# A change to a kernel

A Trainium2 kernel in Tile for eight cores. Each change is traced through the code before it is run; then its result is given, and at the end why.

## The inputs

From the reference program:

~~~python
kernel_name = 'mk_adj_preln_d4_adj_r2_f03cf6'
~~~

The reference program's inputs, by name, type and shape, before any split over the cores:

~~~text
x: bfloat16 [4096, 128]
adj: bfloat16 [4096, 4096]
L0_gnn_W: bfloat16 [128, 128]
L0_gnn_b: bfloat16 [128]
L1_gnn_W: bfloat16 [128, 128]
L1_gnn_b: bfloat16 [128]
L2_gnn_weight: bfloat16 [128, 128]
L2_gnn_a_l: bfloat16 [128]
L2_gnn_a_r: bfloat16 [128]
L2_gnn_b: bfloat16 [128]
L3_gnn_gat_W: bfloat16 [3, 128, 128]
L3_gnn_gat_a: bfloat16 [3, 256, 1]
L3_gnn_edge_Wih: bfloat16 [384, 128]
L3_gnn_edge_Whh: bfloat16 [384, 128]
L3_gnn_edge_bih: bfloat16 [384]
L3_gnn_edge_bhh: bfloat16 [384]
L3_gnn_node_Wih: bfloat16 [384, 128]
L3_gnn_node_Whh: bfloat16 [384, 128]
L3_gnn_node_bih: bfloat16 [384]
L3_gnn_node_bhh: bfloat16 [384]
~~~

## The kernel

This version passes the check below. Parts that the changes do not touch are left out, as marked.

~~~python
from concourse import mybir
import concourse.bass as bass
from concourse.kernels.custom_comms.mesh import tile_mesh_allgather_device
A8 = ("core_a", "core_b", "hbm")
BF = mybir.dt.bfloat16
F32 = mybir.dt.float32
I32 = mybir.dt.int32
OP = mybir.AluOpType
AF = mybir.ActivationFunctionType
AX = mybir.AxisListType
G8 = [list(range(8))]
BIG = 2.0 ** 100
SIZES = [3, 3, 3, 2, 3, 3, 3, 2, 3, 3, 2, 2]
STAGE = 3
def input_shard_spec():
    return {"x": (A8, None), "adj": (A8, None)}
def units():
    out, u = [], 0
    for s in SIZES:
        out.append([(u + k, k) for k in range(s)])
        u += s
    return out
def kernel(tc, ins, outs):
    nc = tc.nc
    out = outs[0]
    V, S, P, T = nc.vector, nc.scalar, nc.gpsimd, nc.tensor
    UN = units()
    ET = mybir.EngineType
    with tc.sbuf_pool(name="sb", bufs=1) as sb, tc.psum_pool(name="ps", bufs=1) as pp, \
            tc.manual_schedule(engines={ET.PE, ET.Activation, ET.DVE, ET.SP, ET.Pool}):
        def pA(shape=(128, 512), dtype=F32):
            return pp.tile(list(shape), dtype, tag="A", bufs=4, name="A")
        def pB():
            return pp.tile([128, 2, 512], F32, tag="B", bufs=2, name="B")
        def st(shape, dtype, name, tag=None, bufs=1):
            if tag is None:
                return sb.tile(list(shape), dtype, name=name)
            return sb.tile(list(shape), dtype, tag=tag, bufs=bufs, name=name)
        def mm(o, l, r, start, stop):
            T.matmul(o, l, r, start=start, stop=stop, skip_group_check=True)
        def allgather(dst, src):
            tile_mesh_allgather_device(tc, dst, src, "R p f -> S p R f", replica_groups=G8)
        S.preload_act_table_set("natural_log_exp_and_others")
# ... lines 44 to 46 left out
        adj_src = ins["adj"][:, :].rearrange("(p t) j -> p t j", t=4)
        wn = st((128, 2, 128), BF, "wn")
        nc.scalar.dma_start(out=wn[:, 0, :], in_=ins["L0_gnn_W"][:, :])
        b0 = st((128, 128), BF, "b0")
        nc.scalar.dma_start(out=b0[:], in_=ins["L0_gnn_b"][:].partition_broadcast(128))
        for t in range(4):
            for h in range(2):
                nc.sync.dma_start(
                    out=adj[:, t, h * 2048:(h + 1) * 2048], in_=adj_src[:, t, h * 2048:(h + 1) * 2048])
        nc.sync.dma_start(out=wn[:, 1, :], in_=ins["L1_gnn_W"][:, :])
        ident = st((128, 128), BF, "ident")
        idf = st((128, 128), F32, "idf")
        ones = st((128, 128), BF, "ones")
# ... lines 60 to 63 left out
        V.memset(ones[:], 1.0)
        P.affine_select(out=ident[:], in_=ones[:], pattern=[[-1, 128]], base=0, channel_multiplier=1,
                        compare_op=OP.is_equal, fill=0.0)
        V.memset(onesf[:], 1.0)
        P.affine_select(out=noti[:], in_=ones[:], pattern=[[-1, 128]], base=0, channel_multiplier=1,
                        compare_op=OP.not_equal, fill=0.0)
        P.affine_select(out=idf[:], in_=onesf[:], pattern=[[-1, 128]], base=0, channel_multiplier=1,
                        compare_op=OP.is_equal, fill=0.0)
        P.affine_select(out=tri[:], in_=ones[:], pattern=[[1, 128]], base=0, channel_multiplier=-1,
                        compare_op=OP.is_gt, fill=0.0)
        P.iota(iota[:], pattern=[[1, 128]], base=0, channel_multiplier=0, allow_small_or_imprecise_dtypes=True)
        eps = st((128, 1), F32, "eps")
        V.memset(eps[:], 1e-5)
        zero4 = st((128, 4), BF, "zero4")
        V.memset(zero4[:], 0.0)
# ... lines 79 to 83 left out
        def ln_pair(xs, p, u, rstd):
            for q in range(2):
                V.bn_stats(bst[:, 2 * p + q, :], xs[:, 2 * p + q, :])
            for q in range(2):
                V.bn_aggr(mv[:, 2 * p + q, :], bst[:, 2 * p + q, :])
            sl = slice(2 * p, 2 * p + 2)
            S.activation(out=lnv[:, sl], in_=mv[:, sl, 1], func=AF.Ln, bias=eps[:, 0:1])
            S.activation(out=rstd[:, sl], in_=lnv[:, sl], func=AF.Exp, scale=-0.5)
            for q in range(2):
                V.tensor_scalar(out=u[:, q, :], in0=xs[:, 2 * p + q, :], scalar1=mv[:, 2 * p + q, 0:1], scalar2=0.0,
                                op0=OP.subtract, op1=OP.max)
        def transposed_pair(u, dtype=BF, copy=None):
            ps = pA((128, 2, 128), dtype)
            for q in range(2):
                T.transpose(ps[:, q, :], u[:, q, :], (ident if dtype == BF else idf)[:])
            uT = st((128, 2, 128), dtype, "uT", tag="uT" + ("" if dtype == BF else "f"), bufs=2)
            (copy or S.copy)(uT[:], ps[:])
            return uT
        rs0 = st((128, 4), F32, "rs0")
        sup0 = st((128, 4, 128), F32, "sup0", tag="x2k", bufs=2)
        psw = pA((128, 128), BF)
        T.transpose(psw[:], wn[:, 0, :], ident[:])
# ... lines 106 to 130 left out
        def pass_unit(lhs_t, s, c, table, F, start, stop):
            mm(acc(lhs_t)[:, 0:F], adjT[:, s, c, lhs_t * 128:(lhs_t + 1) * 128], table[:, 0:F], start, stop)
        def chunk(t, h, on_dve=False):
            src = adj[:, t, h * 2048:(h + 1) * 2048]
            if on_dve:
# ... lines 136 to 145 left out
        def degree(t):
            V.scalar_tensor_tensor(out=deg[:, t, 0:1], in0=rsum[:, t, 0:1], scalar=1.0, in1=rsum[:, t, 1:2],
                                   op0=OP.add, op1=OP.add)
            V.tensor_scalar(out=deg[:, t, 1:2], in0=deg[:, t, 0:1], scalar1=1e-30, scalar2=None, op0=OP.max)
        def degree2(t):
            S.activation(out=deg[:, t, 2:3], in_=deg[:, t, 1:2], func=AF.Ln)
            S.activation(out=deg[:, t, 2:3], in_=deg[:, t, 2:3], func=AF.Exp, scale=-0.5)
        def payload0(t):
            V.scalar_tensor_tensor(out=dis[:, t:t + 1], in0=deg[:, t, 0:1], scalar=0.0, in1=deg[:, t, 2:3],
                                   op0=OP.is_gt, op1=OP.mult)
            V.tensor_scalar(out=pay0[:, t, 0:128], in0=sup0[:, t, :], scalar1=dis[:, t:t + 1], scalar2=None, op0=OP.mult)
            V.tensor_copy(pay0[:, t, 128:129], dis[:, t:t + 1])
        def send0(k):
            lo, n = [(0, 2), (2, 1), (3, 1)][k]
            allgather(full0[k][:].rearrange("p r t f -> p r (t f)"), pay0[:, lo:lo + n, :].rearrange("p t f -> p (t f)"))
        def diag0(t):
            mm(acc(t)[:, 0:129], ident[:], pay0[:, t, 0:129], True, False)
        def pass0(ss, ts, stop=False):
            for t in ts:
                for s in ss:
                    for c in range(8):
                        pass_unit(t, s, c, f0(s, c), 129, False, stop and s == ss[-1] and c == 7)
        chunk(0, 0)
        ps = pA((128, 4, 128))
# ... lines 170 to 207 left out
        dg = st((128, 4), F32, "dg")
# ... lines 209 to 222 left out
        gw = st((128, 3, 128), BF, "gw")
# ... lines 224 to 227 left out
        gru_n = st((128, 4, 3, 128), BF, "gru_n")
        brow = st((2, 2, 512), BF, "brow")
# ... lines 230 to 255 left out
        V.tensor_tensor(out=w2l[:], in0=w4[:], in1=w2[:, 128:132], op=OP.subtract)
# ... lines 257 to 263 left out
        V.tensor_scalar(out=d1[:, :, 0], in0=dg[:], scalar1=1.0, scalar2=None, op0=OP.add)
        V.tensor_copy(d1h[:], d1[:, :, 0])
        V.tensor_tensor(out=d1[:, :, 1], in0=d1[:, :, 0], in1=d1h[:], op=OP.subtract)
# ... lines 267 to 269 left out
        def stageA1(p):
            for t in (2 * p, 2 * p + 1):
                V.scalar_tensor_tensor(out=x1[:, t, :], in0=acc(t)[:, 0:128], scalar=dis[:, t:t + 1], in1=x[:, t, :],
                                       op0=OP.mult, op1=OP.add)
            us[p] = st((128, 2, 128), BF, "u", tag="u", bufs=2)
            ln_pair(x1, p, us[p], rs1)
        def stageC1(p):
            uT = transposed_pair(us[p])
            psl[p] = pA((128, 2, 128))
            for q in range(2):
                mm(psl[p][:, q, :], uT[:, q, :], wT[:, 1, :], q == 0, True)
        def stageB1(p):
            for q in range(2):
                t = 2 * p + q
                V.tensor_scalar(out=pay1[:, t, :], in0=psl[p][:, q, :], scalar1=rs1[:, t:t + 1], scalar2=dis[:, t:t + 1],
                                op0=OP.mult, op1=OP.mult)
            allgather(full1[p][:].rearrange("p r t f -> p r (t f)"),
                      pay1[:, 2 * p:2 * p + 2, :].rearrange("p t f -> p (t f)"))
# ... lines 288 to 290 left out
        def flags(g):
            for k in range(3):
                if k >= SIZES[g]:
                    mm(psf[:, g, k, :], ident[:], zero4[:], False, True)
                    continue
                u = UN[g][k][0]
                s, c = u // 8, u % 8
                for t in range(4):
                    mm(psf[:, g, k, t:t + 1], adj4[:, t, c * 128:(c + 1) * 128, s], ones[:, 0:1], first[0], True)
                    first[0] = False
# ... lines 301 to 332 left out
        def pass1(t, s):
            for c in range(8):
                pass_unit(t, s, c, f1(s, c), 128, False, s == 3 and c == 7)
# ... lines 336 to 341 left out
        V.tensor_scalar(out=flag[:], in0=psf, scalar1=0.0, scalar2=None, op0=OP.is_gt)
        fl1 = st((128, 12, 3), BF, "fl1")
        V.tensor_reduce(out=fl1[:], in_=flag[:], axis=AX.X, op=OP.max)
# ... lines 345 to 347 left out
        V.tensor_tensor(out=prev1[:, :, 2], in0=fl1[:, :, 0], in1=fl1[:, :, 1], op=OP.add)
# ... lines 349 to 356 left out
        V.tensor_reduce(out=mean[:], in_=mvs[:, :, 0], axis=AX.X, op=OP.add)
        V.tensor_scalar(out=mean[:], in0=mean[:], scalar1=0.125, scalar2=None, op0=OP.mult)
        dm = st((128, 8), F32, "dm")
        V.tensor_scalar(out=dm[:], in0=mvs[:, :, 0], scalar1=mean[:, 0:1], scalar2=None, op0=OP.subtract)
        V.tensor_tensor(out=dm[:], in0=dm[:], in1=dm[:], op=OP.mult)
        V.tensor_tensor(out=dm[:], in0=dm[:], in1=mvs[:, :, 1], op=OP.add)
        var = st((128, 1), F32, "var")
        V.tensor_reduce(out=var[:], in_=dm[:], axis=AX.X, op=OP.add)
        V.tensor_scalar(out=var[:], in0=var[:], scalar1=512.0 / 4095.0, scalar2=1e-38, op0=OP.mult, op1=OP.max)
        S.activation(out=var[:], in_=var[:], func=AF.Ln)
        S.activation(out=var[:], in_=var[:], func=AF.Exp, scale=0.5)
        V.tensor_scalar(out=var[:], in0=var[:], scalar1=1e-6, scalar2=None, op0=OP.add)
# ... lines 369 to 371 left out
        V.tensor_scalar(out=dgm[:, 0, :], in0=idf[:], scalar1=mean[:, 0:1], scalar2=rstd[:, 0:1], op0=OP.mult, op1=OP.mult)
        V.tensor_scalar(out=dgm[:, 1, :], in0=idf[:], scalar1=rstd[:, 0:1], scalar2=None, op0=OP.mult)
        pos1 = st((128, 12, 3), F32, "pos1")
        V.scalar_tensor_tensor(out=pos1[:], in0=psp[:], scalar=1.0, in1=fl1[:], op0=OP.add, op1=OP.mult)
        V.tensor_scalar(out=pos1[:], in0=pos1[:], scalar1=-1.0, scalar2=None, op0=OP.add)
        npos1 = st((128, 12, 3), F32, "npos1")
        V.tensor_scalar(out=npos1[:], in0=pos1[:], scalar1=-1.0, scalar2=None, op0=OP.mult)
        oh = st((128, 32, 128), BF, "oh")
        def act_onehots(cols, dst):
            oab = st((128, 4, 128), BF, "oab", tag="oab", bufs=2)
            for k, c in enumerate(cols):
                S.activation(out=oab[:, k, :], in_=iota[:], func=AF.Abs, bias=c)
            S.activation(out=dst, in_=oab[:, 0:len(cols), :], func=AF.Relu, scale=-1.0, bias=1.0)
# ... lines 385 to 413 left out
        adjC1 = R1[:, 0:6144].rearrange("p (g i) -> p g i", g=12)
        mskC1 = R1[:, 6144:12288].rearrange("p (g i) -> p g i", g=12)
        def stageA2(p):
            for t in (2 * p, 2 * p + 1):
                V.scalar_tensor_tensor(out=x2[:, t, :], in0=acc(t)[:, 0:128], scalar=dis[:, t:t + 1], in1=mr_bc[:, 1, :],
                                       op0=OP.mult, op1=OP.mult)
            for t in (2 * p, 2 * p + 1):
                V.tensor_tensor(out=x2[:, t, :], in0=x2[:, t, :], in1=x1b[:, t, :], op=OP.add)
            us[p] = st((128, 2, 128), BF, "u", tag="u", bufs=2)
            ln_pair(x2, p, us[p], rs2)
        def stageC2(p):
            uT = transposed_pair(us[p])
            psl[p] = pA((128, 2, 132))
            for q in range(2):
                mm(psl[p][:, q, :], uT[:, q, :], w2[:], q == 0, False)
                mm(psl[p][:, q, 128:132], uT[:, q, :], w2l[:], False, True)
        def stageB2(p):
            for q in range(2):
                t = 2 * p + q
                S.activation(out=ex[:, t, :], in_=psl[p][:, q, 128:132], func=AF.Exp, scale=rs2[:, t:t + 1])
            for q in range(2):
                t = 2 * p + q
                V.tensor_scalar(out=pay2[:, t, 0:128], in0=psl[p][:, q, 0:128], scalar1=rs2[:, t:t + 1],
                                scalar2=ex[:, t, 2:3], op0=OP.mult, op1=OP.mult)
            V.tensor_copy(pay2[:, 2 * p:2 * p + 2, 128:130], ex[:, 2 * p:2 * p + 2, 2:4])
            allgather(full2[p][:].rearrange("p r t f -> p r (t f)"),
                      pay2[:, 2 * p:2 * p + 2, :].rearrange("p t f -> p (t f)"))
        def compact1(g):
            ps = pA()
            for u, k in UN[g]:
                mm(ps[:], oh[:, u, :], adjTu[:, u, :], k == 0, k == SIZES[g] - 1)
            S.copy(adjC1[:, g, :], ps[:])
        for t in range(2):
            pass1(t, 2)
            pass1(t, 3)
        ps2 = pA((128, 12, 4))
        for g in range(12):
            for u, k in UN[g]:
                mm(ps2[:, g, :], oh[:, u, :], flag[:, g, k, :], g == 0 and k == 0, k == SIZES[g] - 1)
        fl2 = st((128, 3, 4, 4), BF, "fl2")
        prev2 = st((128, 3, 4, 4), BF, "prev2")
# ... lines 455 to 457 left out
        V.tensor_tensor(out=prev2[:, :, 2, :], in0=prev2[:, :, 1, :], in1=fl2[:, :, 1, :], op=OP.add)
        V.tensor_tensor(out=prev2[:, :, 3, :], in0=prev2[:, :, 2, :], in1=fl2[:, :, 2, :], op=OP.add)
        pass1(2, 2)
        pass1(2, 3)
        psp2 = pA((128, 48))
        mm(psp2[:], tri[:], fl2[:].rearrange("p a b t -> p (a b t)"), True, False)
        mm(psp2[:], ones[:], prev2[:].rearrange("p a b t -> p (a b t)"), False, True)
        pass1(3, 2)
        pass1(3, 3)
        pos2 = st((128, 12, 4), F32, "pos2")
        npos2 = st((128, 12, 4), F32, "npos2")
        oh2 = st((128, 12, 4, 128), BF, "oh2", tag="oh2")
        def positions2():
            V.scalar_tensor_tensor(out=pos2[:].rearrange("p g t -> p (g t)"), in0=psp2[:], scalar=1.0,
                                   in1=fl2[:].rearrange("p a b t -> p (a b t)"), op0=OP.add, op1=OP.mult)
            V.tensor_scalar(out=pos2[:], in0=pos2[:], scalar1=-1.0, scalar2=None, op0=OP.add)
            V.tensor_scalar(out=npos2[:], in0=pos2[:], scalar1=-1.0, scalar2=None, op0=OP.mult)
        def onehots2(eng, t, gs):
            for g in gs:
                eng.tensor_scalar(out=oh2[:, g, t, :], in0=iota[:], scalar1=pos2[:, g, t:t + 1], scalar2=None, op0=OP.is_equal)
        stageA2(0)
        compact1(0)
# ... lines 480 to 493 left out
        V.tensor_tensor(out=wd[:], in0=ex[:, :, 0], in1=ex[:, :, 3], op=OP.max)
        V.scalar_tensor_tensor(out=wd[:], in0=dg[:], scalar=0.0, in1=wd[:], op0=OP.not_equal, op1=OP.mult)
        wdd = st((128, 4, 128), BF, "wdd")
        gd = st((128, 4, 128), BF, "gd")
        for t in range(4):
            V.tensor_scalar(out=gd[:, t, :], in0=ident[:], scalar1=ex[:, t, 0:1], scalar2=None, op0=OP.mult)
            V.tensor_scalar(out=wdd[:, t, :], in0=ident[:], scalar1=wd[:, t:t + 1], scalar2=None, op0=OP.mult)
        for g in range(5, 7):
            compact1(g)
        psg = pA()
        mm(psg[:], ones[:], gd[:].rearrange("p t f -> p (t f)"), True, True)
        S.copy(gbc[:], psg[:])
        x2b = st((128, 4, 128), F32, "x2b", tag="x2b")
        V.tensor_tensor(out=x2b[:], in0=x2[:], in1=alr[:, 2, :].unsqueeze(1).to_broadcast([128, 4, 128]), op=OP.add)
        ic = st((128, 4), F32, "ic")
        V.reciprocal(ic[:], ex[:, :, 1])
        V.tensor_scalar(out=ic[:], in0=ic[:], scalar1=1e-12, scalar2=None, op0=OP.mult)
        for g in range(7, 12):
            compact1(g)
        onehots2(V, 1, range(12))
        onehots2(V, 2, range(8))
        act_onehots([npos2[:, 8 + k, 2:3] for k in range(4)], oh2[:, 8:12, 2, :])
        adjC2 = st((128, 4, 3, 128), BF, "adjC2")
        mskC2 = st((128, 4, 3, 128), BF, "mskC2")
        def compact2(t):
            ps = pA((128, 3, 128))
            for G in range(3):
                for k in range(4):
                    g = 4 * G + k
                    mm(ps[:, G, :], oh2[:, g, t, :], adjC1[:, g, t * 128:(t + 1) * 128], G == 0 and k == 0, k == 3)
            S.copy(adjC2[:, t, :, :], ps[:])
            V.tensor_scalar(out=mskC2[:, t, :, :], in0=adjC2[:, t, :, :], scalar1=0.0, scalar2=None, op0=OP.is_gt)
        def gather1(table, F, dst):
            per = 512 // F
            for n, g0 in enumerate(range(0, 12, per)):
                gs = list(range(g0, min(g0 + per, 12)))
                ps = pA((128, len(gs), F))
                for g in gs:
                    for u, k in UN[g]:
                        mm(ps[:, g - g0, :], oh[:, u, :], table(u), g == g0 and k == 0, k == SIZES[g] - 1)
                (S.copy if n % 2 == 0 else V.tensor_copy)(dst[:, g0:g0 + len(gs), :], ps[:])
        R2 = st((128, 16384), BF, "R2", tag="adjT")
        hW = R2[:, 0:4608].rearrange("p (t g f) -> p t g f", t=4, g=3)
        hT2 = R2[:, 4608:6144].rearrange("p (g t f) -> p g t f", g=3, t=4)
        h1C = R2[:, 6144:7680].rearrange("p (g f) -> p g f", g=12)
        xb1 = R2[:, 7680:9240].rearrange("p (g f) -> p g f", g=12)
        for t in range(2):
            compact2(t)
        gather1(lambda u: f2(u), 130, xb1)
        for t in range(2, 4):
            compact2(t)
# ... lines 545 to 548 left out
        den = st((128, 4), F32, "den")
        accB = [pB(), pB()]
        for t in range(4):
            mm(acc(t)[:, 0:129], wdd[:, t, :], pay2[:, t, 0:129], True, False)
        def gather2(t):
            ps = pA((128, 3, 130))
            for G in range(3):
                for k in range(4):
                    g = 4 * G + k
                    mm(ps[:, G, :], oh2[:, g, t, :], xb1[:, g, :], G == 0 and k == 0, k == 3)
            V.tensor_copy(ik2[:, t, :], ps[:, :, 129])
            S.copy(xb2[:, t, :, :], ps[:])
            for G in range(3):
                V.scalar_tensor_tensor(out=W2[:, t, G, :], in0=gbc[:, t * 128:(t + 1) * 128], scalar=ik2[:, t, G:G + 1],
                                       in1=mskC2[:, t, G, :], op0=OP.max, op1=OP.mult)
        rs3 = st((128, 4), F32, "rs3")
        h3 = st((128, 4, 128), F32, "h3")
        u3 = st((128, 4, 128), F32, "u3", tag="x1")
        payq = st((128, 4, 6), BF, "payq")
        fullq = st((128, 8, 4, 6), BF, "fullq")
        psqs = {}
        def stageP3(t):
            for G in range(3):
                mm(acc(t)[:, 0:129], W2[:, t, G, :], xb2[:, t, G, 0:129], False, G == 2)
        def stageA3(p):
            sl = slice(2 * p, 2 * p + 2)
            V.tensor_tensor(out=den[:, sl], in0=accB[p][:, :, 128], in1=ic[:, sl], op=OP.max)
            V.reciprocal(den[:, sl], den[:, sl])
            for t in (2 * p, 2 * p + 1):
                V.scalar_tensor_tensor(out=x3[:, t, :], in0=acc(t)[:, 0:128], scalar=den[:, t:t + 1], in1=x2b[:, t, :],
                                       op0=OP.mult, op1=OP.add)
            ln_pair(x3, p, u3[:, sl, :], rs3)
        def stageC3(p):
            uT = transposed_pair(u3[:, 2 * p:2 * p + 2, :], F32)
            psqs[p] = pA((128, 2, 3))
            for q in range(2):
                mm(psqs[p][:, q, :], uT[:, q, :], wa[:, 2:5], q == 0, True)
        def stageB3(p):
            for part in range(2):
                for q in range(2):
                    t = 2 * p + q
                    if part == 0:
                        V.tensor_scalar(out=payq[:, t, 0:3], in0=psqs[p][:, q, :], scalar1=rs3[:, t:t + 1], scalar2=None,
                                        op0=OP.mult)
                    else:
                        V.scalar_tensor_tensor(out=payq[:, t, 3:6], in0=psqs[p][:, q, :], scalar=rs3[:, t:t + 1],
                                               in1=payq[:, t, 0:3], op0=OP.mult, op1=OP.subtract)
        gather2(0)
        gather2(1)
        stageP3(0)
        gather2(2)
        stageP3(1)
        gather2(3)
        stageA3(0)
        stageP3(2)
        stageP3(3)
        stageC3(0)
        stageA3(1)
        stageB3(0)
        stageC3(1)
        stageB3(1)
        allgather(fullq[:].rearrange("p r t f -> p r (t f)"), payq[:].rearrange("p t f -> p (t f)"))
        pay3 = st((128, 4, 128), BF, "pay3")
        for t in range(4):
            V.tensor_scalar(out=h3[:, t, :], in0=u3[:, t, :], scalar1=rs3[:, t:t + 1], scalar2=None, op0=OP.mult)
        S.copy(pay3[:], h3[:])
        full3 = [st((128, 8, 2, 128), BF, "full3", tag="full", bufs=4) for _ in range(2)]
        for k in range(2):
            allgather(full3[k][:].rearrange("p r t f -> p r (t f)"), pay3[:, 2 * k:2 * k + 2, :].rearrange("p t f -> p (t f)"))
        for a in range(2):
            V.tensor_scalar(out=mskC1[:, 6 * a:6 * a + 6, :], in0=adjC1[:, 6 * a:6 * a + 6, :], scalar1=0.0, scalar2=None, op0=OP.is_gt)
        gru = st((128, 4, 3, 128), BF, "gru")
        for k in range(4):
            ps = pA((128, 3, 128), BF)
            for g in range(3):
                T.transpose(ps[:, g, :], gru_n[:, k, g, :], ident[:])
            S.copy(gru[:, k, :, :], ps[:])
            if k % 2 == 1:
                P.tensor_scalar(out=gru[:, k, 2, :], in0=gru[:, k, 2, :], scalar1=0.5, scalar2=None, op0=OP.mult)
        P.tensor_scalar(out=brow[:, :, 384:512], in0=brow[:, :, 384:512], scalar1=0.5, scalar2=None, op0=OP.mult)
        adjR = st((128, 4, 384), BF, "adjR")
        negR = st((128, 4, 384), BF, "negR")
        for t in range(4):
            ps = pA((128, 384), BF)
            for G in range(3):
                T.transpose(ps[:, G * 128:(G + 1) * 128], adjC2[:, t, G, :], ident[:])
            S.copy(adjR[:, t, :], ps[:])
        V.tensor_scalar(out=negR[:], in0=adjR[:], scalar1=0.0, scalar2=-BIG, op0=OP.is_le, op1=OP.mult)
        sel = st((6, 3, 128), BF, "sel")
        for h in range(3):
            V.tensor_tensor(out=sel[:, h, :], in0=ident[0:6, h:h + 1].to_broadcast([6, 128]),
                            in1=ident[0:6, h + 3:h + 4].to_broadcast([6, 128]), op=OP.add)
        ps = pA((128, 512), BF)
        for t in range(4):
            T.transpose(ps[:, t * 128:(t + 1) * 128], pay3[:, t, :], ident[:])
        h3T = st((128, 512), BF, "h3T")
        S.copy(h3T[:], ps[:])
        q1 = st((128, 12, 6), BF, "q1")
        gather1(lambda u: fullq[:, u % 8, u // 8, :], 6, q1)
        pse = pA((128, 4, 6))
        for t in range(4):
            for g in range(12):
                mm(pse[:, t, :], mskC1[:, g, t * 128:(t + 1) * 128], q1[:, g, :], t == 0 and g == 0, g == 11)
        ee = st((128, 4, 3), F32, "ee")
        V.tensor_reduce(out=ee[:], in_=pse[:].rearrange("p t (k h) -> p t h k", k=2), axis=AX.X, op=OP.add)
        el = st((128, 4, 3), F32, "el")
        V.scalar_tensor_tensor(out=el[:], in0=ee[:], scalar=0.2, in1=ee[:], op0=OP.mult, op1=OP.max)
        paye = st((128, 4, 6), BF, "paye")
        V.tensor_copy(paye[:, :, 0:3], el[:])
        V.tensor_tensor(out=paye[:, :, 3:6], in0=el[:], in1=paye[:, :, 0:3], op=OP.subtract)
        fulle = st((128, 8, 4, 6), BF, "fulle")
        allgather(fulle[:].rearrange("p r t f -> p r (t f)"), paye[:].rearrange("p t f -> p (t f)"))
        f3 = lambda u: full3[u // 16][:, u % 8, (u // 8) % 2, :]
        gather1(f3, 128, h1C)
        e1 = st((128, 12, 6), BF, "e1")
        gather1(lambda u: fulle[:, u % 8, u // 8, :], 6, e1)
        eT = st((6, 4, 384), BF, "eT")
        for G in range(3):
            ps = pA((6, 4, 128))
            for k in range(4):
                g = 4 * G + k
                mm(ps[:], e1[:, g, :], oh2[:, g, :, :], k == 0, k == 3)
            (S.copy if G != 1 else V.tensor_copy)(eT[:, :, G * 128:(G + 1) * 128], ps[:])
        Xs, E, WT = {}, {}, {}
        negm = st((128, 12), F32, "negm")
        Z = st((128, 12), F32, "Z")
        esp = pA()
        def scores(n):
            tp, h = n // 3, n % 3
            X = Xs[n] = pB()
            for q in range(2):
                t = 2 * tp + q
                mm(X[:, q, 0:384], ident[:], negR[:, t, :], True, False)
                mm(X[:, q, 0:384], sel[:, h, :], eT[:, t, :], False, True)
        def soft(n):
            X = Xs[n]
            V.tensor_reduce(out=negm[:, 2 * n:2 * n + 2], in_=X[:, :, 0:384], axis=AX.X, op=OP.max, negate=True)
            Et = E[n] = st((128, 2, 384), BF, "Et", tag="Et", bufs=3)
            for q in range(2):
                S.activation(out=Et[:, q, :], in_=X[:, q, 0:384], func=AF.Exp, bias=negm[:, 2 * n + q:2 * n + q + 1],
                             accum_out=Z[:, 2 * n + q:2 * n + q + 1])
        def weigh(n):
            tp = n // 3
            V.reciprocal(Z[:, 2 * n:2 * n + 2], Z[:, 2 * n:2 * n + 2])
            W = st((128, 2, 384), BF, "W", tag="W", bufs=2)
            for q in range(2):
                V.scalar_tensor_tensor(out=W[:, q, :], in0=E[n][:, q, :], scalar=Z[:, 2 * n + q:2 * n + q + 1],
                                       in1=adjR[:, 2 * tp + q, :], op0=OP.mult, op1=OP.mult)
            ps = pA((128, 2, 3, 128), BF)
            for q in range(2):
                for G in range(3):
                    T.transpose(ps[:, q, G, :], W[:, q, G * 128:(G + 1) * 128], ident[:])
            Wt = WT[n] = st((128, 2, 3, 128), BF, "Wt", tag="Wt", bufs=2)
            S.copy(Wt[:], ps[:])
        def combine(n):
            tp, h = n // 3, n % 3
            for q in range(2):
                t = 2 * tp + q
                for G in range(3):
                    mm(esp[:, t * 128:(t + 1) * 128], hW[:, t, G, h * 128:(h + 1) * 128], WT[n][:, q, G, :],
                       n == 0 and q == 0 and G == 0, h == 2 and G == 2)
        def features(G):
            ps = pA((128, 4, 128))
            for k in range(4):
                g = 4 * G + k
                mm(ps[:], h1C[:, g, :], oh2[:, g, :, :], k == 0, k == 3)
            (V.tensor_copy if G == 1 else S.copy)(hT2[:, G, :, :], ps[:])
        def project(t):
            for G in range(3):
                ps = pA((128, 384))
                mm(ps[:], hT2[:, G, t, :], gw[:].rearrange("p h o -> p (h o)"), True, True)
                if (t + G) % 2 == 0:
                    S.activation(out=hW[:, t, G, :], in_=ps[:], func=AF.Copy, scale=1.0 / 3.0)
                else:
                    V.tensor_scalar(out=hW[:, t, G, :], in0=ps[:], scalar1=1.0 / 3.0, scalar2=None, op0=OP.mult)
        grf = gru[:].rearrange("p k g o -> p k (g o)")
        supT = st((128, 512), BF, "supT")
        esT = st((128, 512), BF, "esT")
        dgf = st((128, 4), F32, "dgf")
        V.tensor_scalar(out=dgf[:], in0=dg[:], scalar1=0.5, scalar2=None, op0=OP.mult)
        xe = st((128, 4, 128), F32, "xe", tag="x2k", bufs=2)
        xo = st((128, 4, 128), BF, "xo")
        fullo = [st((128, 8, 256), BF, "fullo", tag="full", bufs=4) for _ in range(2)]
        def support():
            ps = pA()
            for g in range(12):
                mm(ps[:], h1C[:, g, :], adjC1[:, g, :], g == 0, g == 11)
            S.copy(supT[:], ps[:])
        def cell_mm(o, k, inT, t):
            sl = slice(t * 128, (t + 1) * 128)
            mm(o, ones[0:2, :], brow[:, k, :], True, False)
            mm(o[:, 0:256], h3T[:, sl], grf[:, 2 * k + 1, 0:256], False, False)
            mm(o[:, 384:512], h3T[:, sl], grf[:, 2 * k + 1, 256:384], False, False)
            mm(o[:, 0:384], inT[:, sl], grf[:, 2 * k, :], False, True)
        def bc(cols, p):
            return cols[:, 2 * p:2 * p + 2].unsqueeze(2).to_broadcast([128, 2, 128])
        cell = {}
        def pair(name):
            return st((128, 2, 128), F32, name, tag=name)
        def edge1(p):
            rz = st((128, 2, 256), F32, "rze", tag="rze")
            ib = st((128, 2, 256), F32, "ibe", tag="ibe")
            for q in range(2):
                ps = pA()
                cell_mm(ps[:], 0, supT, 2 * p + q)
                S.activation(out=rz[:, q, :], in_=ps[:, 0:256], func=AF.Tanh, scale=0.5)
                S.copy(ib[:, q, :], ps[:, 256:512])
            nn, w = pair("nne"), pair("we")
            P.tensor_tensor(out=nn[:], in0=rz[:, :, 0:128], in1=ib[:, :, 128:256], op=OP.mult)
            P.tensor_tensor(out=nn[:], in0=nn[:], in1=ib[:, :, 128:256], op=OP.add)
            P.tensor_tensor(out=nn[:], in0=nn[:], in1=ib[:, :, 0:128], op=OP.add)
            for q in range(2):
                t = 2 * p + q
                P.tensor_scalar(out=rz[:, q, 128:256], in0=rz[:, q, 128:256], scalar1=1.0, scalar2=dgf[:, t:t + 1],
                                op0=OP.add, op1=OP.mult)
            P.tensor_tensor(out=w[:], in0=rz[:, :, 128:256], in1=h3[:, 2 * p:2 * p + 2, :], op=OP.mult)
            P.tensor_tensor(out=w[:], in0=w[:], in1=x3[:, 2 * p:2 * p + 2, :], op=OP.add)
            cell[0, p] = (rz, nn, w)
        def edge2(p):
            rz, nn, w = cell[0, p]
            S.activation(out=nn[:], in_=nn[:], func=AF.Tanh)
            P.tensor_tensor(out=rz[:, :, 0:128], in0=bc(dg, p), in1=rz[:, :, 128:256], op=OP.subtract)
            P.tensor_tensor(out=nn[:], in0=rz[:, :, 0:128], in1=nn[:], op=OP.mult)
            P.tensor_tensor(out=xe[:, 2 * p:2 * p + 2, :], in0=w[:], in1=nn[:], op=OP.add)
        def node1(p):
            (S.copy if p == 0 else V.tensor_copy)(esT[:, p * 256:p * 256 + 256], esp[:, p * 256:p * 256 + 256])
            ps = pB()
            rz = st((128, 2, 256), F32, "rzn", tag="rzn")
            for q in range(2):
                cell_mm(ps[:, q, :], 1, esT, 2 * p + q)
            S.activation(out=rz[:], in_=ps[:, :, 0:256], func=AF.Tanh, scale=0.5)
            nn, w = pair("nnn"), pair("wn")
            V.scalar_tensor_tensor(out=nn[:], in0=rz[:, :, 0:128], scalar=1.0, in1=ps[:, :, 384:512], op0=OP.add, op1=OP.mult)
            V.tensor_tensor(out=nn[:], in0=nn[:], in1=ps[:, :, 256:384], op=OP.add)
            S.activation(out=nn[:], in_=nn[:], func=AF.Tanh)
            V.scalar_tensor_tensor(out=rz[:, :, 128:256], in0=rz[:, :, 128:256], scalar=1.0, in1=bc(dgf, p), op0=OP.add, op1=OP.mult)
            V.tensor_tensor(out=w[:], in0=rz[:, :, 128:256], in1=h3[:, 2 * p:2 * p + 2, :], op=OP.mult)
            V.tensor_tensor(out=w[:], in0=w[:], in1=xe[:, 2 * p:2 * p + 2, :], op=OP.add)
            V.tensor_tensor(out=rz[:, :, 0:128], in0=bc(dg, p), in1=rz[:, :, 128:256], op=OP.subtract)
            V.tensor_tensor(out=nn[:], in0=rz[:, :, 0:128], in1=nn[:], op=OP.mult)
            V.tensor_tensor(out=xo[:, 2 * p:2 * p + 2, :], in0=w[:], in1=nn[:], op=OP.add)
            allgather(fullo[p][:], xo[:, 2 * p:2 * p + 2, :].rearrange("p t f -> p (t f)"))
            nc.sync.dma_start(
                out=out[:, :].rearrange("(r p t) f -> p r t f", r=8, p=128)[:, :, 2 * p:2 * p + 2, :],
                in_=fullo[p][:].rearrange("p r (t f) -> p r t f", t=2))
        scores(0)
        scores(1)
        soft(0)
        for G in range(3):
            features(G)
        soft(1)
        project(0)
        project(1)
        weigh(0)
        scores(2)
        soft(2)
        support()
        weigh(1)
        combine(0)
        scores(3)
        soft(3)
        edge1(0)
        combine(1)
        weigh(2)
        scores(4)
        soft(4)
        project(2)
        project(3)
        combine(2)
        edge2(0)
        weigh(3)
        edge1(1)
        node1(0)
        scores(5)
        soft(5)
        combine(3)
        weigh(4)
        combine(4)
        edge2(1)
        weigh(5)
        combine(5)
        node1(1)
~~~

## The check

Each version is built for the chip and then run in the instruction-level simulator with its race detector on. The run must end, and the outputs must be finite and agree with the reference within bounds. A version can fail by a data race, a semaphore race, a deadlock, NaN or inf, wrong values, a read of memory that it has not written, or a refusal by the build. The simulator fills memory that was never written with NaN and refuses most reads of bytes that still belong to an earlier tile. Tile gives a tile its slot at its first write; tiles of one tag take their slots in the order in which the code first writes them, while other ready work may be reordered; a deadlock over slots is found when the kernel is built.

## Change 1, to the kernel above

~~~diff
--- before.py
+++ after.py
@@ -11,7 +11,6 @@
 G8 = [list(range(8))]
 BIG = 2.0 ** 100
 SIZES = [3, 3, 3, 2, 3, 3, 3, 2, 3, 3, 2, 2]
-STAGE = 3
 def input_shard_spec():
     return {"x": (A8, None), "adj": (A8, None)}
 def units():
@@ -513,6 +512,14 @@
         onehots2(V, 1, range(12))
         onehots2(V, 2, range(8))
         act_onehots([npos2[:, 8 + k, 2:3] for k in range(4)], oh2[:, 8:12, 2, :])
+        for a in range(2):
+            V.tensor_scalar(out=mskC1[:, 6 * a:6 * a + 6, :], in0=adjC1[:, 6 * a:6 * a + 6, :], scalar1=0.0, scalar2=None,
+                            op0=OP.is_gt)
+        sel = st((36, 6, 3), BF, "sel")
+        id36 = ident[0:36, 0:36].rearrange("p (a k h) -> p a k h", a=6, k=2)
+        V.tensor_tensor(out=sel[:], in0=id36[:, :, 0, :], in1=id36[:, :, 1, :], op=OP.add)
+        dgf = st((128, 4), F32, "dgf")
+        V.tensor_scalar(out=dgf[:], in0=dg[:], scalar1=0.5, scalar2=None, op0=OP.mult)
         adjC2 = st((128, 4, 3, 128), BF, "adjC2")
         mskC2 = st((128, 4, 3, 128), BF, "mskC2")
         def compact2(t):
@@ -533,8 +540,9 @@
                         mm(ps[:, g - g0, :], oh[:, u, :], table(u), g == g0 and k == 0, k == SIZES[g] - 1)
                 (S.copy if n % 2 == 0 else V.tensor_copy)(dst[:, g0:g0 + len(gs), :], ps[:])
         R2 = st((128, 16384), BF, "R2", tag="adjT")
-        hW = R2[:, 0:4608].rearrange("p (t g f) -> p t g f", t=4, g=3)
-        hT2 = R2[:, 4608:6144].rearrange("p (g t f) -> p g t f", g=3, t=4)
+        h2 = R2[:, 0:1536].rearrange("p (t g f) -> p t g f", t=4, g=3)
+        AT = R2[:, 1536:3072].rearrange("p (a h i) -> p a h i", a=2, h=3)
+        dzn = R2[:, 3072:3584].rearrange("p (a q i) -> p a q i", a=2, q=2)
         h1C = R2[:, 6144:7680].rearrange("p (g f) -> p g f", g=12)
         xb1 = R2[:, 7680:9240].rearrange("p (g f) -> p g f", g=12)
         for t in range(2):
@@ -593,55 +601,63 @@
                     else:
                         V.scalar_tensor_tensor(out=payq[:, t, 3:6], in0=psqs[p][:, q, :], scalar=rs3[:, t:t + 1],
                                                in1=payq[:, t, 0:3], op0=OP.mult, op1=OP.subtract)
+        gru = st((128, 4, 3, 128), BF, "gru")
+        adjR = st((128, 4, 384), BF, "adjR")
+        negR = st((128, 4, 384), BF, "negR")
+        h3T = st((128, 512), BF, "h3T")
+        pay3 = st((128, 4, 128), BF, "pay3")
+        full3 = [st((128, 8, 2, 128), BF, "full3", tag="full", bufs=4) for _ in range(2)]
+        def gru_weights(k):
+            ps = pA((128, 3, 128), BF)
+            for g in range(3):
+                T.transpose(ps[:, g, :], gru_n[:, k, g, :], ident[:])
+            S.copy(gru[:, k, :, :], ps[:])
+        def row_major(t):
+            ps = pA((128, 384), BF)
+            for G in range(3):
+                T.transpose(ps[:, G * 128:(G + 1) * 128], adjC2[:, t, G, :], ident[:])
+            S.copy(adjR[:, t, :], ps[:])
+        def send3(p):
+            for t in (2 * p, 2 * p + 1):
+                S.activation(out=pay3[:, t, :], in_=u3[:, t, :], func=AF.Copy, scale=rs3[:, t:t + 1])
+        def gather3(p):
+            allgather(full3[p][:].rearrange("p r t f -> p r (t f)"), pay3[:, 2 * p:2 * p + 2, :].rearrange("p t f -> p (t f)"))
         gather2(0)
         gather2(1)
         stageP3(0)
         gather2(2)
         stageP3(1)
         gather2(3)
-        stageA3(0)
+        gru_weights(0)
         stageP3(2)
         stageP3(3)
+        gru_weights(1)
+        stageA3(0)
+        send3(0)
+        gather3(0)
         stageC3(0)
+        row_major(0)
+        row_major(1)
         stageA3(1)
+        send3(1)
         stageB3(0)
         stageC3(1)
+        gru_weights(2)
         stageB3(1)
         allgather(fullq[:].rearrange("p r t f -> p r (t f)"), payq[:].rearrange("p t f -> p (t f)"))
-        pay3 = st((128, 4, 128), BF, "pay3")
-        for t in range(4):
-            V.tensor_scalar(out=h3[:, t, :], in0=u3[:, t, :], scalar1=rs3[:, t:t + 1], scalar2=None, op0=OP.mult)
-        S.copy(pay3[:], h3[:])
-        full3 = [st((128, 8, 2, 128), BF, "full3", tag="full", bufs=4) for _ in range(2)]
-        for k in range(2):
-            allgather(full3[k][:].rearrange("p r t f -> p r (t f)"), pay3[:, 2 * k:2 * k + 2, :].rearrange("p t f -> p (t f)"))
-        for a in range(2):
-            V.tensor_scalar(out=mskC1[:, 6 * a:6 * a + 6, :], in0=adjC1[:, 6 * a:6 * a + 6, :], scalar1=0.0, scalar2=None, op0=OP.is_gt)
-        gru = st((128, 4, 3, 128), BF, "gru")
-        for k in range(4):
-            ps = pA((128, 3, 128), BF)
-            for g in range(3):
-                T.transpose(ps[:, g, :], gru_n[:, k, g, :], ident[:])
-            S.copy(gru[:, k, :, :], ps[:])
-            if k % 2 == 1:
-                P.tensor_scalar(out=gru[:, k, 2, :], in0=gru[:, k, 2, :], scalar1=0.5, scalar2=None, op0=OP.mult)
-        P.tensor_scalar(out=brow[:, :, 384:512], in0=brow[:, :, 384:512], scalar1=0.5, scalar2=None, op0=OP.mult)
-        adjR = st((128, 4, 384), BF, "adjR")
-        negR = st((128, 4, 384), BF, "negR")
-        for t in range(4):
-            ps = pA((128, 384), BF)
-            for G in range(3):
-                T.transpose(ps[:, G * 128:(G + 1) * 128], adjC2[:, t, G, :], ident[:])
-            S.copy(adjR[:, t, :], ps[:])
+        gather3(1)
+        tiny = st((128, 1), F32, "tiny")
+        S.activation(out=tiny[:], in_=eps[:], func=AF.Tanh)
+        gru_weights(3)
+        row_major(2)
+        row_major(3)
+        for k in (1, 3):
+            V.tensor_scalar(out=gru[:, k, 2, :], in0=gru[:, k, 2, :], scalar1=0.5, scalar2=None, op0=OP.mult)
+        V.tensor_scalar(out=brow[:, :, 384:512], in0=brow[:, :, 384:512], scalar1=0.5, scalar2=None, op0=OP.mult)
         V.tensor_scalar(out=negR[:], in0=adjR[:], scalar1=0.0, scalar2=-BIG, op0=OP.is_le, op1=OP.mult)
-        sel = st((6, 3, 128), BF, "sel")
-        for h in range(3):
-            V.tensor_tensor(out=sel[:, h, :], in0=ident[0:6, h:h + 1].to_broadcast([6, 128]),
-                            in1=ident[0:6, h + 3:h + 4].to_broadcast([6, 128]), op=OP.add)
         ps = pA((128, 512), BF)
         for t in range(4):
             T.transpose(ps[:, t * 128:(t + 1) * 128], pay3[:, t, :], ident[:])
-        h3T = st((128, 512), BF, "h3T")
         S.copy(h3T[:], ps[:])
         q1 = st((128, 12, 6), BF, "q1")
         gather1(lambda u: fullq[:, u % 8, u // 8, :], 6, q1)
@@ -658,28 +674,51 @@
         V.tensor_tensor(out=paye[:, :, 3:6], in0=el[:], in1=paye[:, :, 0:3], op=OP.subtract)
         fulle = st((128, 8, 4, 6), BF, "fulle")
         allgather(fulle[:].rearrange("p r t f -> p r (t f)"), paye[:].rearrange("p t f -> p (t f)"))
-        f3 = lambda u: full3[u // 16][:, u % 8, (u // 8) % 2, :]
-        gather1(f3, 128, h1C)
-        e1 = st((128, 12, 6), BF, "e1")
-        gather1(lambda u: fulle[:, u % 8, u // 8, :], 6, e1)
-        eT = st((6, 4, 384), BF, "eT")
-        for G in range(3):
-            ps = pA((6, 4, 128))
-            for k in range(4):
-                g = 4 * G + k
-                mm(ps[:], e1[:, g, :], oh2[:, g, :, :], k == 0, k == 3)
-            (S.copy if G != 1 else V.tensor_copy)(eT[:, :, G * 128:(G + 1) * 128], ps[:])
-        Xs, E, WT = {}, {}, {}
+        for t in range(4):
+            P.tensor_scalar(out=h3[:, t, :], in0=u3[:, t, :], scalar1=rs3[:, t:t + 1], scalar2=None, op0=OP.mult)
+        Xs, E, WT, psT, psAT, eT = {}, {}, {}, {}, {}, {}
         negm = st((128, 12), F32, "negm")
         Z = st((128, 12), F32, "Z")
-        esp = pA()
+        e1 = st((128, 12, 6), BF, "e1")
+        grf = gru[:].rearrange("p k g o -> p k (g o)")
+        supT = st((128, 512), BF, "supT")
+        esT = st((128, 512), BF, "esT")
+        xe = st((128, 4, 128), F32, "xe", tag="x2k", bufs=2)
+        xo = st((128, 4, 128), BF, "xo")
+        fullo = [st((128, 8, 256), BF, "fullo", tag="full", bufs=4) for _ in range(2)]
+        f3 = lambda u: full3[u // 16][:, u % 8, (u // 8) % 2, :]
+        def features(t):
+            ps = pA((128, 3, 128))
+            for G in range(3):
+                for k in range(4):
+                    g = 4 * G + k
+                    mm(ps[:, G, :], oh2[:, g, t, :], h1C[:, g, :], G == 0 and k == 0, k == 3)
+            (S.copy if t % 2 == 0 else V.tensor_copy)(h2[:, t, :, :], ps[:])
+        e2s = {}
+        def escore(p):
+            ps = pA((128, 2, 3, 6))
+            for q in range(2):
+                for G in range(3):
+                    for k in range(4):
+                        g = 4 * G + k
+                        mm(ps[:, q, G, :], oh2[:, g, 2 * p + q, :], e1[:, g, :], q == 0 and G == 0 and k == 0, k == 3)
+            e2 = e2s[p] = st((128, 36), BF, "e2", tag="e2", bufs=2)
+            V.tensor_copy(e2[:], ps[:].rearrange("p q g f -> p (q g f)"))
+        def escore_t(p):
+            ps = pA((36, 128), BF)
+            T.transpose(ps[:], e2s[p][:], ident[:])
+            eT[p] = st((36, 128), BF, "eT", tag="eT", bufs=2)
+            V.tensor_copy(eT[p][:], ps[:])
+        def neg(n):
+            X = Xs[n] = pB()
+            for q in range(2):
+                mm(X[:, q, 0:384], ident[:], negR[:, 2 * (n // 3) + q, :], True, False)
         def scores(n):
-            tp, h = n // 3, n % 3
-            X = Xs[n] = pB()
-            for q in range(2):
-                t = 2 * tp + q
-                mm(X[:, q, 0:384], ident[:], negR[:, t, :], True, False)
-                mm(X[:, q, 0:384], sel[:, h, :], eT[:, t, :], False, True)
+            p, h = n // 3, n % 3
+            for q in range(2):
+                for G in range(3):
+                    mm(Xs[n][:, q, G * 128:(G + 1) * 128], sel[:, 3 * q + G, h:h + 1].to_broadcast([36, 128]), eT[p][:],
+                       False, G == 2)
         def soft(n):
             X = Xs[n]
             V.tensor_reduce(out=negm[:, 2 * n:2 * n + 2], in_=X[:, :, 0:384], axis=AX.X, op=OP.max, negate=True)
@@ -688,58 +727,48 @@
                 S.activation(out=Et[:, q, :], in_=X[:, q, 0:384], func=AF.Exp, bias=negm[:, 2 * n + q:2 * n + q + 1],
                              accum_out=Z[:, 2 * n + q:2 * n + q + 1])
         def weigh(n):
-            tp = n // 3
+            p = n // 3
             V.reciprocal(Z[:, 2 * n:2 * n + 2], Z[:, 2 * n:2 * n + 2])
             W = st((128, 2, 384), BF, "W", tag="W", bufs=2)
-            for q in range(2):
-                V.scalar_tensor_tensor(out=W[:, q, :], in0=E[n][:, q, :], scalar=Z[:, 2 * n + q:2 * n + q + 1],
-                                       in1=adjR[:, 2 * tp + q, :], op0=OP.mult, op1=OP.mult)
-            ps = pA((128, 2, 3, 128), BF)
-            for q in range(2):
+            V.tensor_tensor(out=W[:], in0=E[n][:], in1=adjR[:, 2 * p:2 * p + 2, :], op=OP.mult)
+            for q in range(2):
+                V.tensor_scalar(out=dzn[:, n % 2, q, :], in0=ident[:], scalar1=Z[:, 2 * n + q:2 * n + q + 1], scalar2=None,
+                                op0=OP.mult)
+            E[n] = W
+        def turn(n):
+            Wt = WT[n] = st((128, 2, 3, 128), BF, "Wt", tag="Wt", bufs=2)
+            for q in range(2):
+                ps = pA((128, 3, 128))
                 for G in range(3):
-                    T.transpose(ps[:, q, G, :], W[:, q, G * 128:(G + 1) * 128], ident[:])
-            Wt = WT[n] = st((128, 2, 3, 128), BF, "Wt", tag="Wt", bufs=2)
-            S.copy(Wt[:], ps[:])
+                    mm(ps[:, G, :], E[n][:, q, G * 128:(G + 1) * 128], dzn[:, n % 2, q, :], G == 0, True)
+                S.copy(Wt[:, q, :, :], ps[:])
         def combine(n):
-            tp, h = n // 3, n % 3
-            for q in range(2):
-                t = 2 * tp + q
+            p = n // 3
+            ps = psAT[n] = pA((128, 2, 128))
+            for q in range(2):
                 for G in range(3):
-                    mm(esp[:, t * 128:(t + 1) * 128], hW[:, t, G, h * 128:(h + 1) * 128], WT[n][:, q, G, :],
-                       n == 0 and q == 0 and G == 0, h == 2 and G == 2)
-        def features(G):
-            ps = pA((128, 4, 128))
-            for k in range(4):
-                g = 4 * G + k
-                mm(ps[:], h1C[:, g, :], oh2[:, g, :, :], k == 0, k == 3)
-            (V.tensor_copy if G == 1 else S.copy)(hT2[:, G, :, :], ps[:])
-        def project(t):
-            for G in range(3):
-                ps = pA((128, 384))
-                mm(ps[:], hT2[:, G, t, :], gw[:].rearrange("p h o -> p (h o)"), True, True)
-                if (t + G) % 2 == 0:
-                    S.activation(out=hW[:, t, G, :], in_=ps[:], func=AF.Copy, scale=1.0 / 3.0)
-                else:
-                    V.tensor_scalar(out=hW[:, t, G, :], in0=ps[:], scalar1=1.0 / 3.0, scalar2=None, op0=OP.mult)
-        grf = gru[:].rearrange("p k g o -> p k (g o)")
-        supT = st((128, 512), BF, "supT")
-        esT = st((128, 512), BF, "esT")
-        dgf = st((128, 4), F32, "dgf")
-        V.tensor_scalar(out=dgf[:], in0=dg[:], scalar1=0.5, scalar2=None, op0=OP.mult)
-        xe = st((128, 4, 128), F32, "xe", tag="x2k", bufs=2)
-        xo = st((128, 4, 128), BF, "xo")
-        fullo = [st((128, 8, 256), BF, "fullo", tag="full", bufs=4) for _ in range(2)]
+                    mm(ps[:, q, :], h2[:, 2 * p + q, G, :], WT[n][:, q, G, :], q == 0 and G == 0, G == 2)
+        def take(n):
+            V.tensor_scalar(out=AT[:, n // 3, n % 3, :], in0=psAT[n][:].rearrange("p q i -> p (q i)"), scalar1=1.0 / 3.0,
+                            scalar2=None, op0=OP.mult)
+        def project(p):
+            ps = pA((128, 256))
+            for h in range(3):
+                mm(ps[:], gw[:, h, :], AT[:, p, h, :], h == 0, h == 2)
+            (S.copy if p == 0 else V.tensor_copy)(esT[:, p * 256:p * 256 + 256], ps[:])
         def support():
             ps = pA()
-            for g in range(12):
-                mm(ps[:], h1C[:, g, :], adjC1[:, g, :], g == 0, g == 11)
+            for t in range(4):
+                for G in range(3):
+                    mm(ps[:, t * 128:(t + 1) * 128], h2[:, t, G, :], adjC2[:, t, G, :], t == 0 and G == 0, G == 2)
             S.copy(supT[:], ps[:])
-        def cell_mm(o, k, inT, t):
+        def cell_pre(o, k, t):
             sl = slice(t * 128, (t + 1) * 128)
             mm(o, ones[0:2, :], brow[:, k, :], True, False)
             mm(o[:, 0:256], h3T[:, sl], grf[:, 2 * k + 1, 0:256], False, False)
             mm(o[:, 384:512], h3T[:, sl], grf[:, 2 * k + 1, 256:384], False, False)
-            mm(o[:, 0:384], inT[:, sl], grf[:, 2 * k, :], False, True)
+        def cell_in(o, k, inT, t):
+            mm(o[:, 0:384], inT[:, t * 128:(t + 1) * 128], grf[:, 2 * k, :], False, True)
         def bc(cols, p):
             return cols[:, 2 * p:2 * p + 2].unsqueeze(2).to_broadcast([128, 2, 128])
         cell = {}
@@ -750,7 +779,8 @@
             ib = st((128, 2, 256), F32, "ibe", tag="ibe")
             for q in range(2):
                 ps = pA()
-                cell_mm(ps[:], 0, supT, 2 * p + q)
+                cell_pre(ps[:], 0, 2 * p + q)
+                cell_in(ps[:], 0, supT, 2 * p + q)
                 S.activation(out=rz[:, q, :], in_=ps[:, 0:256], func=AF.Tanh, scale=0.5)
                 S.copy(ib[:, q, :], ps[:, 256:512])
             nn, w = pair("nne"), pair("we")
@@ -770,61 +800,97 @@
             P.tensor_tensor(out=rz[:, :, 0:128], in0=bc(dg, p), in1=rz[:, :, 128:256], op=OP.subtract)
             P.tensor_tensor(out=nn[:], in0=rz[:, :, 0:128], in1=nn[:], op=OP.mult)
             P.tensor_tensor(out=xe[:, 2 * p:2 * p + 2, :], in0=w[:], in1=nn[:], op=OP.add)
-        def node1(p):
-            (S.copy if p == 0 else V.tensor_copy)(esT[:, p * 256:p * 256 + 256], esp[:, p * 256:p * 256 + 256])
-            ps = pB()
+        ncell = {}
+        def node_pre(p):
+            if p == 1:
+                ps = pB()
+                ncell[p] = [ps[:, q, :] for q in range(2)]
+            else:
+                ncell[p] = [pA()[:] for q in range(2)]
+            for q in range(2):
+                cell_pre(ncell[p][q], 1, 2 * p + q)
+        def node(p):
             rz = st((128, 2, 256), F32, "rzn", tag="rzn")
-            for q in range(2):
-                cell_mm(ps[:, q, :], 1, esT, 2 * p + q)
-            S.activation(out=rz[:], in_=ps[:, :, 0:256], func=AF.Tanh, scale=0.5)
             nn, w = pair("nnn"), pair("wn")
-            V.scalar_tensor_tensor(out=nn[:], in0=rz[:, :, 0:128], scalar=1.0, in1=ps[:, :, 384:512], op0=OP.add, op1=OP.mult)
-            V.tensor_tensor(out=nn[:], in0=nn[:], in1=ps[:, :, 256:384], op=OP.add)
+            for q in range(2):
+                cell_in(ncell[p][q], 1, esT, 2 * p + q)
+                S.activation(out=rz[:, q, :], in_=ncell[p][q][:, 0:256], func=AF.Tanh, scale=0.5)
+            for q in range(2):
+                V.scalar_tensor_tensor(out=nn[:, q, :], in0=rz[:, q, 0:128], scalar=1.0, in1=ncell[p][q][:, 384:512],
+                                       op0=OP.add, op1=OP.mult)
+            for q in range(2):
+                V.tensor_tensor(out=nn[:, q, :], in0=nn[:, q, :], in1=ncell[p][q][:, 256:384], op=OP.add)
             S.activation(out=nn[:], in_=nn[:], func=AF.Tanh)
             V.scalar_tensor_tensor(out=rz[:, :, 128:256], in0=rz[:, :, 128:256], scalar=1.0, in1=bc(dgf, p), op0=OP.add, op1=OP.mult)
             V.tensor_tensor(out=w[:], in0=rz[:, :, 128:256], in1=h3[:, 2 * p:2 * p + 2, :], op=OP.mult)
+            V.tensor_tensor(out=rz[:, :, 0:128], in0=bc(dg, p), in1=rz[:, :, 128:256], op=OP.subtract)
             V.tensor_tensor(out=w[:], in0=w[:], in1=xe[:, 2 * p:2 * p + 2, :], op=OP.add)
-            V.tensor_tensor(out=rz[:, :, 0:128], in0=bc(dg, p), in1=rz[:, :, 128:256], op=OP.subtract)
             V.tensor_tensor(out=nn[:], in0=rz[:, :, 0:128], in1=nn[:], op=OP.mult)
             V.tensor_tensor(out=xo[:, 2 * p:2 * p + 2, :], in0=w[:], in1=nn[:], op=OP.add)
             allgather(fullo[p][:], xo[:, 2 * p:2 * p + 2, :].rearrange("p t f -> p (t f)"))
             nc.sync.dma_start(
                 out=out[:, :].rearrange("(r p t) f -> p r t f", r=8, p=128)[:, :, 2 * p:2 * p + 2, :],
                 in_=fullo[p][:].rearrange("p r (t f) -> p r t f", t=2))
+        gather1(f3, 128, h1C)
+        gather1(lambda u: fulle[:, u % 8, u // 8, :], 6, e1)
+        features(0)
+        escore(0)
+        features(1)
+        escore_t(0)
+        neg(0)
+        neg(1)
         scores(0)
+        soft(0)
         scores(1)
-        soft(0)
-        for G in range(3):
-            features(G)
+        escore(1)
+        features(2)
+        features(3)
         soft(1)
-        project(0)
-        project(1)
+        support()
         weigh(0)
+        neg(2)
         scores(2)
+        turn(0)
+        escore_t(1)
         soft(2)
-        support()
+        combine(0)
+        edge1(0)
         weigh(1)
-        combine(0)
+        neg(3)
         scores(3)
+        turn(1)
         soft(3)
-        edge1(0)
+        take(0)
         combine(1)
         weigh(2)
+        neg(4)
         scores(4)
+        turn(2)
+        edge2(0)
         soft(4)
-        project(2)
-        project(3)
+        take(1)
         combine(2)
-        edge2(0)
+        edge1(1)
         weigh(3)
-        edge1(1)
-        node1(0)
+        neg(5)
         scores(5)
+        turn(3)
+        take(2)
         soft(5)
+        project(0)
         combine(3)
+        node_pre(0)
+        edge2(1)
         weigh(4)
+        turn(4)
+        node(0)
+        node_pre(1)
+        take(3)
+        weigh(5)
         combine(4)
-        edge2(1)
-        weigh(5)
+        turn(5)
+        take(4)
         combine(5)
-        node1(1)
+        take(5)
+        project(1)
+        node(1)
~~~

### Trace

1. Hunks in order.
 a. `STAGE = 3` goes.
 b. mskC1, `sel` (now (36, 6, 3)) and `dgf` are written earlier, on Vector.
 c. R2 views: hW and hT2 become h2 (0:1536), AT (1536:3072), dzn (3072:3584).
 d. gru, adjR, pay3, full3 work becomes helpers interleaved with gather2/stageP3/stageA3; gather3(0) precedes the fullq allgather; gru and brow scalings move from Pool to Vector; a Tanh into `tiny` is added.
 e. h3 moves to Pool. eT becomes (36, 128) per pair through e2; scores splits into neg and scores.
 f. weigh makes a diagonal dzn; turn, take, a new combine and project(p) appear; esp goes; support reads h2 and adjC2.
 g. cell_mm splits into cell_pre/cell_in; node1 into node_pre/node; the closing schedule is rewritten.

2. STAGE: no printed line reads it. Whether an omitted line does cannot be seen.

3. mskC1 early: it reads adjC1, all 12 groups of which are written by `compact1(g)` up to `range(7, 12)`, just above. It writes R1[:, 6144:12288], first read at `pse`. Where W2 and xb2 live is in omitted lines, so overlap with R1 cannot be excluded on paper; nothing printed places them there.

4. sel: `id36` views 36 columns as a=6, k=2, h=3. Row p of sel[:, a, h] is 1 at p=6a+h and p=6a+3+h. For a=5, h=2 these are 32 and 35, inside 36. Both inputs start at partition 0, so the Vector quadrant rule is met.

5. R2 sizes: h2 4·3·128=1536; AT 2·3·256=1536; dzn 2·2·128=512. They end at 3584, below h1C at 6144, within the old hW range. No printed view overlaps them.

6. Moved sends: is rs3 ready when `send3(0)` reads it? `stageA3(0)` stands before it, and ln_pair writes u3 and rs3 there. The scale is a [128,1] pointer, which ACTIVATE accepts. send3(1) follows stageA3(1), gather3(1) follows send3(1). stageA3(0) now follows stageP3(3); it needs only stageP3(0) and (1).

7. Tag "full", 4 slots: full3[0] and full3[1] still come in that order. The readers of full1 are in pass1, those of full2 in the xb1 gather; both precede gather3(0). The first-write order full2, full3, fullo is kept. All cores run one code, so the changed order (full3[0], fullq, full3[1]) agrees across cores. Protection of remote buffers is inside the allgather helper.

8. gru: transposes k=0..3 all precede `for k in (1, 3)` on Vector, and grf is read much later. brow is scaled before the first cell_pre in edge1(0). negR follows row_major(2) and (3). `tiny` is written and never read; eps is already set.

9. h3 on Pool: inputs u3, rs3, output h3, all SBUF, so no PSUM access. Its readers edge1 and node come after. No Pool instruction before it needs h3.

10. escore: ps (128,2,3,6) has one start at q=0,G=0,k=0. Later regions find bits clear and overwrite on k=0, then add. Flattened index is 18q+6G+f = 6(3q+G)+f, matching sel's a=3q+G. The transpose takes e2 [128,36] to a bf16 [36,128] PSUM tile, dtype as input. Then scores gives X[i, q, G·128+j] = e[h]+e[h+3] for j, the old sum.
 Is the weight operand `sel[...].to_broadcast([36, 128])` legal? It steps 0 over 128 columns; the Trainium skill's TensorE page allows fast weight load at column steps from -1,023 to 1,024, which contains 0. Partition comes from dim 0, 36 rows. Nothing found refuses it.

11. neg/scores banks: each X is two banks, one per q. `neg` starts each bank over 0:384, and three G writes add on disjoint columns. Two B slots: neg(0), neg(1); neg(2) needs X0, read out by soft(0) above it; neg(3) follows soft(1); neg(4) follows soft(2); neg(5) follows soft(3); node_pre(1) follows soft(5). eT[1] from escore_t(1) precedes scores(3). Closed.

12. weigh/turn: out[j,i] = Σ W[i',j]·dzn[i',i] = W[i,j]/Z[i], as the old transpose of scaled weights. Rounding 1/Z to bf16 adds about one more bf16 rounding per row; by itself it is of the size already present in Wt. dzn alternates on n%2: weigh(2) rewrites slot 0 after turn(0).
 Et has 3 slots: soft(3) follows weigh(0), soft(4) weigh(1), soft(5) weigh(2). W and Wt have 2, each consumed by turn and combine in order.

13. combine/take/project: psAT[f, q, i] sums h2ᵀ·Wt over G. AT is times 1/3. project gives out[o,i] = Σ_h Σ_f gw[f,h,o]·AT[f,i], the old product with the linear steps reassociated. project(0) follows take(0), (1), (2); project(1) follows take(3), (4), (5). esT columns 0:256 are written before node(0).

14. features/support: h2[j,t,G,f] is selected by oh2; adjC2 is selected by the same oh2. Their product over j and G gives adjC1's sum over nonzero entries, provided second-level compaction holds them all; the attention already needs that. One start for the bank, then disjoint columns.

15. Tag A, four slots, the tight window. Tiles: project(0) frees at once; combine(3) holds psAT[3] to take(3), which comes after node(0). node_pre(0) takes two more. turn(4) then needs two in turn with one slot left.
 Would slots rotate strictly, q=1 would need psAT[3]'s slot, whose reader take(3) sits behind node(0) on Vector, behind cell_in on PE, behind turn(4): a cycle. Does allocation rotate? The scheduler allocates slots from a free pool, and the old esp, held from combine(0) to node1(1) across dozens of A tiles, could not live under strict rotation. So q=1 takes q=0's slot after its `S.copy(Wt[:, q, :, :], ps[:])`. Apart from the work ahead of it on Scalar, that copy waits only on PE and on Wt's slot, WT[2], freed by combine(2) earlier. No cycle.

16. Other A windows: psAT[0] with edge1(0) and turn(1): only psAT[0] is held across, the others are freed by their own `S.copy`. Fine.

17. SBUF rotation: rze, ibe, nne, we are single; edge2(0) precedes edge1(1). rzn and nnn: node(0) precedes node(1). Space shrinks: the old eT (3072 B) and sel (768 B) outweigh e2, eT, sel and tiny.

18. node: cell_pre starts a full 512-column bank, cell_in adds on 0:384 later; nothing else starts in that bank meanwhile. The swapped rz write follows its last reader, the nn product. All four ncell tiles are read by Scalar and Vector only after cell_in.

19. Weighing: no fault is certain. The riskiest new access is turn(4)'s second A tile; the `S.copy` of its first half closes it. Remaining doubt lies in the zero-step weight operand, the extra bf16 rounding, and omitted lines. The version is expected to pass.

Verdict before the run: it passes the check (chance of passing: 81 in 100).

### Result

The version passed the check.

## Why change 1 passed

A near version deadlocked:

~~~text
concourse.bass_interp.DeadlockException: Deadlock detected!
Tile rze_2109 (needed by I-2116, InstActivation from kernel.py::784) is waiting for a slot of tag 'rze' (without tag= or offset=, a tile's tag is its name) of pool 'sb' (bufs=1); all of that tag's slots are held by rze_2022.
Tile A_2180 (needed by I-2181, InstMatmult from kernel.py::39) is waiting for a slot of tag 'A' (without tag= or offset=, a tile's tag is its name) of pool 'ps' (bufs=4); all of that tag's slots are held by A_2111, A_2118, A_2165, A_2170.
If the tiles on a line above must be live at the same time, raise bufs= for their tag or give some of them another tag.
[cut]
~~~

From that version to this one:

~~~diff
--- before.py
+++ after.py
@@ -867,9 +867,9 @@
         scores(4)
         turn(2)
-        edge1(1)
         edge2(0)
         soft(4)
         take(1)
         combine(2)
+        edge1(1)
         weigh(3)
         neg(5)
~~~

The easiest place to break was tag `rze`, one slot: `rz = st((128, 2, 256), F32, "rze", tag="rze")`. `edge1(0)` fills it, `edge2(0)` is its last user (`cell[0, p] = (rz, nn, w)`), and `edge1(1)` then needs the same slot. What keeps the version right is `edge2(0)` ahead of `edge1(1)` in the schedule.

The near version had `edge1(1)` first. Its message says I-2116, an activation, waits for `rze`, held by rze_2022: the `Tanh` of `edge1(1)`, held by the tile of `edge1(0)`. The release needs `edge2(0)`, whose `S.activation(out=nn[:], in_=nn[:], func=AF.Tanh)` stands later on Scalar, and whose Pool instructions stand behind those of `edge1(1)`. All five engines are named in `tc.manual_schedule`, and the deadlock fits each of them keeping the order of the code, so that `edge2(0)` cannot overtake.

The second message line follows. By the numbering, A_2111 and A_2118 are likely the cells of `edge1(1)`, and A_2165 and A_2170 the two halves of `turn(3)`, all waiting for Scalar reads, which are I-2116 itself or stand behind it; A_2180 is likely `project(0)`.

The rule, one slot freed only by the last user of its tile, comes from the code and the message. Tile found the cycle, so the near version gives no program.

The trace in hindsight. The forecast was right. Step 17 decided it: "edge2(0) precedes edge1(1)" is the line the near version lacked. Step 19 named the second A tile of `turn(4)` as the riskiest access; the near run points at `rze` instead.

False: step 15, "across dozens of A tiles": between `combine(0)` and `node1(1)` the old code takes 14 (4 in `edge1`, 6 in `project(2)` and `project(3)`, 4 in `weigh(2)` to `weigh(5)`); still far over four slots, so its argument stands. Step 18, "All four ncell tiles": three tiles, since `node_pre(1)` uses two slices of one `pB()`. Step 12 undercounts: beside the rounding of 1/Z, `S.copy(Wt[:, q, :, :], ps[:])` now rounds an fp32 product to bf16, where the old transposes moved bf16 values unchanged.

Steps 3 and 7 rest partly on left-out lines: `compact1` for groups 1 to 4, and `f1` and `f2`. The pass settles the simulator's acceptance of the zero-step weight operand, the bf16 rounding and the A slots; none of it is shown on a chip.

To carry over. When a hand-ordered schedule is rewritten around a single-slot tag, check for each tag that the last user of the old tile is issued before the first write of the next, on every engine queue between them.
